# A change to a kernel

A Trainium2 kernel in raw Bass. Each change is traced through the code before it is run; then its result is given, and at the end why.

## The inputs

From the reference program:

~~~python
kernel_name = 'mk_adj_ffn_d1_adj_r2_54eb05'
~~~

The reference program's inputs, by name, type and shape:

~~~text
x: float32 [1354, 256]
adj: float32 [1354, 1354]
L0_gnn_Wq: float32 [256, 2048]
L0_gnn_Wk: float32 [256, 2048]
L0_gnn_Wv: float32 [256, 2048]
L0_gnn_Wout: float32 [2048, 256]
L0_ffn_Wg: float32 [256, 8]
L0_ffn_bg: float32 [8]
L0_ffn_W1: float32 [8, 256, 1024]
L0_ffn_b1: float32 [8, 1024]
L0_ffn_W2: float32 [8, 1024, 256]
L0_ffn_b2: float32 [8, 256]
~~~

## The kernel

This version passes the check below. Parts that the changes do not touch are left out, as marked.

~~~python
from contextlib import ExitStack
import concourse.bass as bass
from concourse import mybir
ALU = mybir.AluOpType
ACT = mybir.ActivationFunctionType
AX = mybir.AxisListType
F32 = mybir.dt.float32
F16 = mybir.dt.float16
I32 = mybir.dt.int32
U32 = mybir.dt.uint32
P = 128
N = 1354
D = 256
H = 8
E = 8
FF = 1024
DT = D // P
FT = FF // P
T = (N + P - 1) // P
TAIL = N - (T - 1) * P
TP = T // 2
NP = T * P
BLOCKS = (2 * N + E * (P - 1)) // P
WIN = N // 8 + 2
PAD = 16
QW = PAD + NP
CH = [(0, 512), (512, 512), (1024, N - 1024)]
PG = [(0, 4), (4, 4), (8, T - 8)]
XR, YR = 4, 4
QUADS = (BLOCKS - 1) // 4
GROUPS = 15
EPS = 1e-5
S_X = 2.0 ** 8
S_W = 2.0 ** 9
S_Q = 2.0 ** 5
S_V = 2.0 ** 8
S_P = 2.0 ** 12
S_H = 2.0 ** 6
S_LOGIT = S_Q * S_Q * 16.0
HALF = 0.5
S_ACC = S_P * S_V
S_G = 2.0 ** 10
assert BLOCKS == 4 * QUADS + 1
MASKED = -1.0e6
class Map:
    def __init__(self, arena):
        self.arena, self.at = arena, 0
    def take(self, cols, dt):
        size = 4 if dt in (F32, I32, U32) else 2
        view = self.arena[:, self.at // 2:(self.at + cols * size) // 2]
        self.at += cols * size
        return view if dt == F16 else view.bitcast(dt)
def build(nc, x, adj, Wq, Wk, Wv, Wout, Wg, bg, W1, b1, W2, b2, out, w_split, yn_rows):
    with ExitStack() as ctx:
        def sb(name, shape, dt):
            return ctx.enter_context(nc.sbuf_tensor(name, shape, dt))
        def sem(name):
            return ctx.enter_context(nc.semaphore(name))
        ARENA = 198528 // 2
# ... lines 60 to 63 left out
        wscale = sb("wscale", [P, 1], F32)
        zero = sb("zero", [P, 1], F32)
# ... lines 66 to 71 left out
        shift = sb("shift", [P, 1], F32)
        act_dummy = sb("act_dummy", [P, 1], F32)
        recip = sb("recip", [P, 1], F32)
        norm = sb("norm", [P, 1], F32)
# ... lines 76 to 78 left out
        rstd = sb("rstd", [P, T], F32)
        m = Map(arena)
        wqkv = [m.take(2 * DT * H * D, F16).rearrange("p (s f n) -> p s f n", s=2, f=DT) for _ in range(3)]
        wk_s, wq_s, wv_s = wqkv
        xnT = m.take(2 * DT * NP, F16).rearrange("p (s f n) -> p s f n", s=2, f=DT)
        vT = m.take(2 * DT * QW, F16).rearrange("p (s f n) -> p s f n", s=2, f=DT)
        kT = m.take(2 * DT * QW, F16).rearrange("p (s f n) -> p s f n", s=2, f=DT)
        at_q = m.at
        qT = m.take(2 * DT * QW, F16).rearrange("p (s f n) -> p s f n", s=2, f=DT)
        m2 = Map(arena)
        m2.at = at_q
        xn = m2.take(T * D, F32).rearrange("p (t d) -> p t d", d=D)
        vo = m.take(2 * T * D, F16).rearrange("p (s t d) -> p s t d", s=2, d=D)
        wo_s = m.take(2 * DT * D, F16).rearrange("p (s f n) -> p s f n", s=2, f=DT)
        wo_in = m.take(DT * D, F32).rearrange("p (f n) -> p f n", f=DT)
        bias = m.take(T * N, F32).rearrange("p (t n) -> p t n", n=N)
        logits = m.take(N, F32)
        prob = m.take(NP, F32)
        probT = m.take(2 * NP, F16).rearrange("p (s n) -> p s n", s=2)
        at_stage = m.at
        stage = m.take(3 * 1024, F32).rearrange("p (s n) -> p s n", s=3)
        assert m.at <= 2 * ARENA, m.at
        split_out = stage[:, 2, :].bitcast(F16).rearrange("p (s n) -> p s n", s=2)
        b1rows = logits[0:E * FT, 0:P]
        ROOM = 9
        late = T - -(-ROOM * 1024 // N)
        w_room = bias[:, late:T, :].rearrange("p t n -> p (t n)")
        w_in = [w_room[:, 1024 * c:1024 * (c + 1)] for c in range(ROOM)] + [stage[:, c, :] for c in range(3)]
        masked = stage[:, 0:2, :].rearrange("p s n -> p (s n)")[:, 0:N]
        f = Map(arena)
        we = f.take(E * 8192, F16).rearrange("p (e n) -> p e n", e=E)
        w1_s = [we[:, :, 2048 * s:2048 * (s + 1)].rearrange("p e (f n) -> p e f n", f=DT) for s in range(2)]
        w2_s = [we[:, :, 4096 + 2048 * s:4096 + 2048 * (s + 1)].rearrange("p e (f n) -> p e f n", f=FT)
                for s in range(2)]
        f_x = f.take(T * 2 * D, F16)
        ynT = f_x.rearrange("p (t s f n) -> p t s f n", t=T, s=2, f=DT)
        xb = f_x[:, 0:XR * 2 * D].rearrange("p (j n) -> p j n", j=XR)
        yb = f_x[:, XR * 2 * D:(XR + YR) * 2 * D].bitcast(F32).rearrange("p (j d) -> p j d", j=YR)
        yn = f.take(T * D, F32).rearrange("p (t d) -> p t d", d=D)
        ynsp = f.take(T * 2 * D, F16).rearrange("p (t s d) -> p t s d", s=2, d=D)
        b2bc = f.take(E * D, F32).rearrange("p (e d) -> p e d", d=D)
        hid = f.take(FF, F32)
        hT = f.take(2 * FF, F16).rearrange("p (s f n) -> p s f n", s=2, f=FT)
        xT = f.take(2 * D, F16).rearrange("p (s f n) -> p s f n", s=2, f=DT)
        w1_lo = yn.rearrange("p t d -> p (t d)").bitcast(F16)[:, 0:2 * 2048].rearrange("p (j f n) -> p j f n", j=2, f=DT)
        row_hot = ynsp.rearrange("p t s d -> p (t s d)")[:, 0:2 * T * P].rearrange("p (k t n) -> p k t n", k=2, t=T)
        block_hot = f.take(2 * T * BLOCKS, F16).rearrange("p (k t j) -> p k t j", k=2, t=T)
        block_id = f.take(2 * T * BLOCKS, F16).rearrange("p (k t j) -> p k t j", k=2, t=T)
        f.at = max(f.at, at_stage)
        wg_sb = f.take(DT * E, F32).rearrange("p (f e) -> p f e", f=DT)
        wg_s = f.take(2 * DT * E, F16).rearrange("p (s f e) -> p s f e", s=2, f=DT)
# ... lines 130 to 168 left out
        jexp = f.take(BLOCKS + 1, F32)
        jword = f.take(QUADS, F32)
        block_expert = f.take(QUADS, I32)
        assert f.at <= 2 * ARENA, f.at
        ps = ctx.enter_context(nc.psum_tensor("ps", [P, 8, 512], F32))
        flat = ps[:, :, :].rearrange("p b n -> p (b n)")
        S_BANK = (6, 7, 5)
        T_BANK, O_BANK = 1, 0
        xt_bank = ps[:, 0, 0:D].bitcast(F16)
        ynT_ps = [ps[:, b, 0:D].bitcast(F16) for b in (4, 5, 1, 2)]
        H_BANK, Y_BANK = 1, 3
        glog_ps = ps[:, 6, 0:T * E].rearrange("p (t e) -> p t e", e=E)
        rank = ps[:, 7, 0:(T + 1) * E].rearrange("p (t e) -> p t e", e=E)
        token_ps, gate_ps = ps[:, 4, 0:BLOCKS], ps[:, 5, 0:BLOCKS]
        names = """consts_ready x_tail_zero x_loaded0 x_loaded b1_loaded stats_done meanvar_done var_done std_done rstd_done
            xn_ready xT_done xT_hi xT_lo b1_done b1_ready w_hi w_lo
            masks_made masks_ready pads_ready prob_pad
            wo_free wo_loaded wo_hi wo_ready proj_done proj_hi proj_lo
            qk_done logits_done chunkmax_done rowmax_ready shift_ready exp_done t_done p_hi p_lo av_done recip_ready norm_ready acc_done
            stage_free piece_loaded0 piece_loaded1 piece_hi piece_scaled piece_split piece_stored
            stats2_done meanvar2_done var2_done std2_done rstd2_done yn_ready ynsp_hi ynsp_lo ynT_done ynT_ready
            gate_in wg_hi wg_lo gate_done glog_ready top8_ready idx_ready idxf_ready gap_ready expgap_ready den_ready gate1_ready
            gate2_ready gate_ready onehot_ready chosen_ready rank_done countsi_ready padi_ready padf_ready ends_ready
            base_e_ready slot_e_ready pick_ready slotf_ready sloti_ready rowi_ready rowf_ready blockf_ready
            row_hot_ready block_hot_ready block_id_ready token_done spare_ready token_ready
            gate_hi gate_lo block_gate_ready slot_gate_done slot_gate_ready
            jcmp_ready jexp_ready jmin_ready block_expert_ready route_ints route_consts
            base_ready yn_stored base_stored b2_loaded experts_ready x_in ex_T ex_x ex_w ex_h gelu_done ex_h_hi ex_h_lo ex_o
            y_sum ys_ready mixed""".split()
        s = {n: sem(n) for n in names}
        w_loaded = [sem(f"w_loaded{c}") for c in range(12)]
        expert_loaded = [sem(f"expert_loaded{e}") for e in range(E)]
        def head_start(h):
            return 169 * h + h // 4, PAD - (2 * h - 8 * (h // 4))
        assert N // 8 == 169 and N % 8 == 2
        PAIR = (4, 6, 2, 0) * 3 + (2, 0, 4)
        def pair(k):
            b = PAIR[k]
            return ps[:, b:b + 2, :].rearrange("p b (j n) -> p (b j) n", j=2)
        def group_io(k, part, c0):
            if k >= 12:
                a, n = PG[k - 12]
                return vo[:, part, a:a + n, :], pair(k)[:, 0:n, :], S_V / (S_Q * S_W)
            buf, q = (kT, qT, vT)[k // 4], k % 4
            rows = buf[:, part, q // 2, bass.ds(c0, 8 * WIN)].rearrange("p (t b) -> p b t", b=8)
            return rows[:, 4 * (q % 2):4 * (q % 2) + 4, :], pair(k)[:, :, 0:WIN], S_Q / (S_X * S_W)
        def col(buf, t):
            return buf[:, bass.ds(t, 1)]
        def sl(buf, t):
            return buf[:, bass.ds(t, 1), :].rearrange("p t n -> p (t n)")
        W1r = W1.rearrange("e k n -> (e k) n")
        W2r = W2.rearrange("e k n -> (e k) n")
        ADJ = [(0, 1), (1, late), (late, T - 1), (T - 1, T)]
        adj_in = [sem(f"adj_in{k}") for k in range(len(ADJ))]
        def experts_of(eng, i, n=5):
            word = eng.value_load(block_expert[0:1, bass.ds(i, 1)], min_val=0, max_val=E ** 6 - 1)
            return [eng.snap((word // E ** u) % E, min_val=0, max_val=E - 1) for u in range(n)]
        def token_rows(dram, view):
            left = N + P - NP
            return ((dram[0:NP, :].rearrange("(t p) d -> p t d", p=P), view), (dram[NP:N + P, :], view[0:left, 0, :]))
        block = ctx.enter_context(nc.Block())
        @block.sync
        def _(sp):
# ... lines 232 to 236 left out
            for c in range(12):
                w, ft, half = (Wk, Wq, Wv)[c // 4], c // 2 % 2, c % 2
                sp.dma_start(w_in[c], w[ft * P:(ft + 1) * P, half * 1024:(half + 1) * 1024]).then_inc(w_loaded[c], 16)
            def wout(h):
                sp.wait_ge(s["wo_free"], h + 1)
                sp.dma_start(wo_in, Wout[bass.ds(h * D, D), :].rearrange("(f p) n -> p f n", p=P)).then_inc(s["wo_loaded"], 16)
            def expert_weights(e):
                for q in range(4):
                    sp.wait_ge(s["stage_free"], e * 4 + q + 1)
                    if q < 2:
                        src = W1r[bass.ds(e * D + q * P, P), :]
                        dst = stage[:, q % 2, :]
                    else:
                        src = W2r[bass.ds(e * FF + (q - 2) * 512, 512), :].rearrange("(f p) n -> p f n", p=P)
                        dst = stage[:, q % 2, :].rearrange("p (f n) -> p f n", n=D)
                    sp.dma_start(dst, src).then_inc(s[f"piece_loaded{q % 2}"], 16)
            wout(0)
            for k, (a, b) in enumerate(ADJ[0:3]):
                if k == 2:
                    sp.wait_ge(s["w_lo"], ROOM)
                sp.dma_start(bias[:, a:b, :], adj[a * P:b * P, :].rearrange("(t p) n -> p t n", p=P)).then_inc(adj_in[k], 16)
            sp.wait_ge(s["masks_made"], 1)
            sp.dma_start(bias[0:TAIL, T - 1, :], adj[(T - 1) * P:N, :]).then_inc(adj_in[3], 16)
            expert_weights(0)
            with sp.Fori(1, H) as h:
                wout(h)
                expert_weights(h)
            sp.wait_ge(s["piece_stored"], 16 * 4 * E)
            sp.dma_start(wg_sb, Wg.rearrange("(f p) e -> p f e", p=P)).then_inc(s["gate_in"], 16)
            sp.dma_start(bgbc, bg.partition_broadcast(P)).then_inc(s["gate_in"], 16)
            def expert_in(e):
                sp.dma_start(we[:, e, :].rearrange("p (k n) -> p k n", k=4), w_split[e * P:(e + 1) * P, :, :]).then_inc(expert_loaded[e], 16)
            def experts_in(es):
                for e in es:
                    sp.wait_ge(expert_loaded[e], 16)
                    sp.sem_inc(s["experts_ready"], 1)
            sp.wait_ge(s["proj_done"], GROUPS * H)
            for e in range(4):
                expert_in(e)
            experts_in(range(4))
            sp.wait_ge(s["qk_done"], 3 * T * H)
            expert_in(4)
            sp.wait_ge(s["ynsp_lo"], T)
            for rows, view in token_rows(yn_rows, ynsp.rearrange("p t s d -> p t (s d)")):
                sp.dma_start(rows, view).then_inc(s["yn_stored"], 16)
            sp.wait_ge(s["acc_done"], T * H + 1)
            sp.dma_start(b2bc, b2.partition_broadcast(P)).then_inc(s["b2_loaded"], 16)
            expert_in(5)
            sp.wait_ge(s["base_ready"], 1)
            for rows, view in token_rows(out, acc[:, :, :]):
                sp.dma_start(rows, view).then_inc(s["base_stored"], 16)
            sp.wait_ge(s["x_in"], 16 * (XR + 1))
            expert_in(6)
            expert_in(7)
            experts_in(range(4, E))
            sp.wait_ge(s["mixed"], 16 * BLOCKS)
        @block.gpsimd
        def _(pool):
            gp = nc.gpsimd
            gp.memset(ident[:], 0.0).then_inc(s["consts_ready"], 1)
            pool.wait_ge(s["consts_ready"], 1)
            gp.affine_select(out=ident[:], in_=ident[:], compare_op=ALU.not_equal, fill=1.0, base=0,
                             pattern=[[-1, P]], channel_multiplier=1).then_inc(s["consts_ready"], 1)
            pool.wait_ge(s["consts_ready"], 2)
            gp.tensor_scalar(ident16[:], ident[:], 1.0, None, ALU.mult).then_inc(s["consts_ready"], 1)
            gp.memset(wscale[:], S_W).then_inc(s["consts_ready"], 1)
            gp.memset(zero[:], 0.0).then_inc(s["consts_ready"], 1)
            gp.memset(prob[:, N:NP], 0.0).then_inc(s["prob_pad"], 1)
            pool.wait_ge(s["w_lo"], ROOM)
            gp.memset(bias[:, T - 1, :], 0.0).then_inc(s["masks_made"], 1)
            pool.wait_ge(s["w_lo"], 12)
            for k, (a, b) in enumerate(ADJ):
                pool.wait_ge(adj_in[k], 16)
                for t in range(a, b):
                    row = bias[:, t, :]
                    gp.tensor_scalar(masked, row, 0.0, HALF * MASKED, ALU.is_equal, ALU.mult).then_inc(s["masks_made"], 1)
                    pool.wait_ge(s["masks_made"], t + 2)
                    gp.tensor_tensor(row, row, masked, ALU.add).then_inc(s["masks_ready"], 1)
                    pool.wait_ge(s["masks_ready"], t + 1)
            pool.wait_ge(s["consts_ready"], 5)
            gp.memset(pool_credit[:], 0.0).then_inc(s["stage_free"], 2)
            with pool.Fori(0, E) as e:
                for q in range(4):
                    n = e * 4 + q
                    src = stage[:, q % 2, :]
                    pool.wait_ge(s[f"piece_loaded{q % 2}"], 32 * e + 16 * (q // 2) + 16)
                    gp.tensor_tensor(src, src, wscale[:].to_broadcast([P, 1024]), ALU.mult).then_inc(s["piece_scaled"], 1)
                    pool.wait_ge(s["piece_scaled"], n + 1)
                    gp.tensor_tensor(split_out[:, 0, :], src, zero[:].to_broadcast([P, 1024]), ALU.add).then_inc(s["piece_hi"], 1)
                    pool.wait_ge(s["piece_hi"], n + 1)
                    gp.tensor_tensor(split_out[:, 1, :], src, split_out[:, 0, :], ALU.subtract).then_inc(s["stage_free"], 1)
                    pool.wait_ge(s["stage_free"], n + 3)
                    a, c = 2 * (q // 2), (q % 2) * 1024
                    dst = w_split[bass.ds(e * P, P), a:a + 2, c:c + 1024]
                    gp.dma_start(dst, split_out).then_inc(s["piece_stored"], 16)
                    pool.wait_ge(s["piece_stored"], 16 * n + 16)
            pool.wait_ge(s["piece_stored"], 16 * 4 * E)
            gp.iota(iota_i, pattern=[[1, P]], base=0, channel_multiplier=0).then_inc(s["route_ints"], 1)
            gp.iota(jb_i, pattern=[[P, BLOCKS + 1]], base=0, channel_multiplier=0).then_inc(s["route_ints"], 1)
# ... lines 336 to 341 left out
            gp.memset(onesr, 1.0).then_inc(s["route_consts"], 1)
            pool.wait_ge(s["route_ints"], 7)
            gp.tensor_scalar(iota_f, iota_i, 1.0, None, ALU.mult).then_inc(s["route_consts"], 1)
            gp.tensor_scalar(jb_f, jb_i, 1.0, None, ALU.mult).then_inc(s["route_consts"], 1)
# ... lines 346 to 348 left out
            gp.affine_select(out=tri, in_=tri, compare_op=ALU.is_ge, fill=0.0, base=-1,
                             pattern=[[1, P]], channel_multiplier=-1).then_inc(s["route_consts"], 1)
            pool.wait_ge(s["route_consts"], 7)
            gp.tensor_tensor(ids[:, 0:T], ids[:, 0:T], rowok[:, :, 0], ALU.mult).then_inc(s["route_consts"], 1)
            def gather(j):
                gp.indirect_dma_start(xb[:, j % XR, :], None, yn_rows[:, :],
                                      bass.IndirectOffsetOnAxis(ap=token[:, j:j + 1], axis=0)).then_inc(s["x_in"], 16)
            pool.wait_ge(s["token_ready"], 1)
            pool.wait_ge(s["yn_stored"], 32)
            pool.wait_ge(s["gate_done"], 1)
            for j in range(XR):
                if j > 0:
                    pool.wait_ge(s["x_in"], 16 * j)
                gather(j)
            for j in range(BLOCKS):
                if j + XR < BLOCKS:
                    pool.wait_ge(s["ex_T"], j + 1)
                    pool.wait_ge(s["x_in"], 16 * (j + XR))
                    gather(j + XR)
                pool.wait_ge(s["ys_ready"], j + 1)
                if j == 0:
                    pool.wait_ge(s["base_stored"], 32)
                else:
                    pool.wait_ge(s["mixed"], 16 * j)
                gp.indirect_dma_start(out[:, :], bass.IndirectOffsetOnAxis(ap=token[:, j:j + 1], axis=0), yb[:, j % YR, :], None,
                                      compute_op=ALU.add).then_inc(s["mixed"], 16)
        @block.scalar
        def _(act):
            A = nc.scalar
            def copy(dst, src, scale):
                return A.activation(dst, src, ACT.Copy, scale=scale)
            def weights_hi(chunks):
                for c in chunks:
                    act.wait_ge(w_loaded[c], 16)
                    copy(wqkv[c // 4][:, 0, (c // 2) % 2, (c % 2) * 1024:(c % 2 + 1) * 1024], w_in[c], S_W).then_inc(s["w_hi"], 1)
            weights_hi(range(2))
            act.wait_ge(s["var_done"], 1)
            A.activation(std[:], std[:], ACT.Sqrt).then_inc(s["std_done"], 1)
            act.wait_ge(s["consts_ready"], 5)
            A.activation(act_dummy[:], zero[:], ACT.Exp)
            weights_hi(range(2, 3))
            for k in range(TP + 1):
                w = 2 * P if k < TP else P
                act.wait_ge(s["xT_done"], k + 1)
                copy(xnT[:, 0, :, 2 * P * k:2 * P * k + w], ps[:, k, 0:2 * w].rearrange("p (f n) -> p f n", f=DT), S_X
                     ).then_inc(s["xT_hi"], 1)
            def probs(h, t):
                i = h * T + t
                act.wait_ge(s["shift_ready"], i + 1)
                A.activation(prob[:, 0:N], logits, ACT.Exp, bias=shift[:], scale=1.0 / HALF,
                             accum_out=col(sums, t)).then_inc(s["exp_done"], 1)
            def probs_hi(i):
                for g_, (c0, k) in enumerate(PG):
                    act.wait_ge(s["t_done"], 3 * i + g_ + 1)
                    copy(probT[:, 0, c0 * P:(c0 + k) * P], ps[:, T_BANK + g_, 0:k * P], S_P).then_inc(s["p_hi"], 1)
            def head(h, first=False, last=False):
                _, c0 = head_start(h)
                for k in range(GROUPS):
                    if k == 4 and first:
                        weights_hi(range(8, 12))
                    if k == 8:
                        act.wait_ge(s["wo_loaded"], 16 * h + 16)
                        copy(wo_s[:, 0, :, :], wo_in, S_W).then_inc(s["wo_hi"], 1)
                    if k == 12:
                        probs(h, 0)
                    act.wait_ge(s["proj_done"], GROUPS * h + k + 1)
                    dst, src, scale = group_io(k, 0, c0)
                    copy(dst, src, scale).then_inc(s["proj_hi"], 1)
                with act.Fori(0, T - 1) as t:
                    i = h * T + t
                    probs_hi(i)
                    probs(h, t + 1)
                if last:
                    act.wait_ge(s["var2_done"], 1)
                    A.activation(std[:, 0:T - 1], std[:, 0:T - 1], ACT.Sqrt).then_inc(s["std2_done"], 1)
                probs_hi(h * T + T - 1)
            weights_hi(range(3, 8))
            head(0, first=True)
            with act.Fori(1, H - 1) as h:
                head(h)
            act.wait_ge(s["gate_in"], 32)
            copy(wg_s[:, 0, :, :], wg_sb, S_W).then_inc(s["wg_hi"], 1)
            head(H - 1, last=True)
            for t in range(T + 2):
                if t == 5:
                    act.wait_ge(s["var2_done"], 2)
                    A.activation(std[:, T - 1:T], std[:, T - 1:T], ACT.Sqrt).then_inc(s["std2_done"], 1)
                    A.activation(act_dummy[:], zero[:], ACT.Exp)
                if t < T:
                    act.wait_ge(s["yn_ready"], t + 1)
                    copy(ynsp[:, t, 0, :], yn[:, t, :], S_X).then_inc(s["ynsp_hi"], 1)
                if t >= 2:
                    act.wait_ge(s["ynT_done"], t - 1)
                    copy(ynT[:, t - 2, :, :, :].rearrange("p s f n -> p (s f n)"), ynT_ps[(t - 2) % 4], 1.0).then_inc(s["ynT_ready"], 1)
            act.wait_ge(s["gap_ready"], 1)
            A.activation(expgap, gap, ACT.Exp).then_inc(s["expgap_ready"], 1)
            A.activation(act_dummy[:], zero[:], ACT.Gelu)
            def gelu(j, e):
                for ft in range(FT):
                    if ft % 4 == 0:
                        act.wait_ge(s["ex_h"], 2 * j + ft // 4 + 1)
                        act.wait_ge(s["ex_h_lo"], 2 * j + ft // 4 + 1)
                    last = A.activation(hid[:, ft * P:(ft + 1) * P], flat[:, 512 * H_BANK + ft * P:512 * H_BANK + (ft + 1) * P],
                                        ACT.Gelu, bias=b1T[:, bass.ds(e * FT + ft, 1)], scale=1.0 / (S_X * S_W))
                    if ft % 4 == 3:
                        last.then_inc(s["gelu_done"], 1)
            act.wait_ge(s["block_expert_ready"], 1)
            gelu(0, experts_of(A, 0)[0])
            with act.Fori(0, QUADS) as i:
# ... lines 458 to 461 left out
        def _(dve):
            V = nc.vector
            def row_stats(tag, t):
                return V.bn_stats(stats[:, t, :], acc[:, t, :]).then_inc(s["stats%s_done" % tag], 1)
            def row_vars(tag, a, b, eps):
                dve.wait_ge(s["stats%s_done" % tag], b)
                for t in range(a, b):
                    V.bn_aggr(meanvar[:, t, :], stats[:, t, :]).then_inc(s["meanvar%s_done" % tag], 1)
                dve.wait_ge(s["meanvar%s_done" % tag], b)
                V.tensor_scalar(std[:, a:b], meanvar[:, a:b, 1], eps, None, ALU.add).then_inc(s["var%s_done" % tag], 1)
            def row_scales(tag, a, b, n):
                dve.wait_ge(s["std%s_done" % tag], n)
                V.reciprocal(rstd[:, a:b], std[:, a:b]).then_inc(s["rstd%s_done" % tag], 1)
                dve.wait_ge(s["rstd%s_done" % tag], n)
            def normalise(dst, t):
                return V.tensor_scalar(dst[:, t, :], acc[:, t, :], meanvar[:, t, 0:1], rstd[:, t:t + 1], ALU.subtract, ALU.mult)
            V.memset(acc[:, T - 1, :], 0.0).then_inc(s["x_tail_zero"], 1)
            for t in range(T):
                if t == 0:
                    dve.wait_ge(s["x_loaded0"], 16)
                if t == TP:
                    dve.wait_ge(s["x_loaded"], 32)
                row_stats("", t)
            row_vars("", 0, T, EPS)
            row_scales("", 0, T, 1)
            for t in range(T):
                normalise(xn, t).then_inc(s["xn_ready"], 1)
            for k in range(TP + 1):
                w = 2 * P if k < TP else P
                dve.wait_ge(s["xT_hi"], k + 1)
                V.scalar_tensor_tensor(xnT[:, 1, :, 2 * P * k:2 * P * k + w], ps[:, k, 0:2 * w].rearrange("p (f n) -> p f n", f=DT),
                                       S_X, xnT[:, 0, :, 2 * P * k:2 * P * k + w], ALU.mult, ALU.subtract).then_inc(s["xT_lo"], 1)
            def weights_lo(chunks):
                for c in chunks:
                    w = wqkv[c // 4][:, :, (c // 2) % 2, (c % 2) * 1024:(c % 2 + 1) * 1024]
                    dve.wait_ge(s["w_hi"], c + 1)
                    V.scalar_tensor_tensor(w[:, 1, :], w_in[c], S_W, w[:, 0, :], ALU.mult, ALU.subtract).then_inc(s["w_lo"], 1)
            def row_logits(h, t, c):
                i = h * T + t
                c0, w = CH[c]
                dve.wait_ge(s["qk_done"], 3 * i + c + 1)
                if c == 0:
                    dve.wait_ge(s["masks_ready"], t + 1)
                V.scalar_tensor_tensor(logits[:, c0:c0 + w], ps[:, S_BANK[c], 0:w], HALF / S_LOGIT,
                                       bias[:, bass.ds(t, 1), c0:c0 + w].rearrange("p t n -> p (t n)"),
                                       ALU.mult, ALU.add).then_inc(s["logits_done"], 1)
            def row_max(h, t, c):
                c0, w = CH[c]
                dve.wait_ge(s["logits_done"], 3 * (h * T + t) + c + 1)
                V.tensor_reduce(chunkmax[:, c:c + 1], logits[:, c0:c0 + w], AX.X, ALU.max).then_inc(s["chunkmax_done"], 1)
            def row_shift(h, t):
                i = h * T + t
                dve.wait_ge(s["chunkmax_done"], 3 * i + 3)
                V.tensor_reduce(col(rowmax, t), chunkmax[:, 0:3], AX.X, ALU.max).then_inc(s["rowmax_ready"], 1)
                dve.wait_ge(s["rowmax_ready"], i + 1)
                V.tensor_scalar(shift[:], col(rowmax, t), -1.0 / HALF, None, ALU.mult).then_inc(s["shift_ready"], 1)
            def probs_lo(i, g_):
                c0, k = PG[g_]
                dve.wait_ge(s["p_hi"], 3 * i + g_ + 1)
                V.scalar_tensor_tensor(probT[:, 1, c0 * P:(c0 + k) * P], ps[:, T_BANK + g_, 0:k * P], S_P,
                                       probT[:, 0, c0 * P:(c0 + k) * P], ALU.mult, ALU.subtract).then_inc(s["p_lo"], 1)
            def gather_rows(h, t):
                i = h * T + t
                V.reciprocal(recip[:], col(sums, t)).then_inc(s["recip_ready"], 1)
                dve.wait_ge(s["recip_ready"], i + 1)
                V.scalar_tensor_tensor(norm[:], col(rowmax, t), 0.5 * HALF * MASKED, recip[:], ALU.is_gt, ALU.mult).then_inc(s["norm_ready"], 1)
                dve.wait_ge(s["norm_ready"], i + 1)
                dve.wait_ge(s["av_done"], i + 1)
                V.scalar_tensor_tensor(sl(acc, t), ps[:, O_BANK, 0:D], norm[:], sl(acc, t), ALU.mult, ALU.add).then_inc(s["acc_done"], 1)
            def expert_inputs(t):
                if t < T:
                    normalise(yn, t).then_inc(s["yn_ready"], 1)
                if t >= 1:
                    dve.wait_ge(s["ynsp_hi"], t)
                    V.scalar_tensor_tensor(ynsp[:, t - 1, 1, :], yn[:, t - 1, :], S_X, ynsp[:, t - 1, 0, :],
                                           ALU.mult, ALU.subtract).then_inc(s["ynsp_lo"], 1)
            def tile(h, t):
                i = h * T + t
# ... lines 540 to 550 left out
            def head(h, first=False, last=False):
                _, c0 = head_start(h)
                for k in range(GROUPS):
                    if k == 4 and first:
                        weights_lo(range(8, 12))
                        dve.wait_ge(s["xn_ready"], T)
                        V.tensor_scalar(acc[:, :, :], acc[:, :, :], S_ACC, None, ALU.mult).then_inc(s["acc_done"], 1)
                    if k == 8:
                        dve.wait_ge(s["wo_hi"], h + 1)
                        V.scalar_tensor_tensor(wo_s[:, 1, :, :], wo_in, S_W, wo_s[:, 0, :, :], ALU.mult, ALU.subtract).then_inc(s["wo_free"], 1)
                    if k == 12:
                        for c in range(3):
                            row_logits(h, 0, c)
                            row_max(h, 0, c)
                        row_shift(h, 0)
                    dve.wait_ge(s["proj_hi"], GROUPS * h + k + 1)
                    hi, src, scale = group_io(k, 0, c0)
                    lo, _, _ = group_io(k, 1, c0)
                    V.scalar_tensor_tensor(lo, src, scale, hi, ALU.mult, ALU.subtract).then_inc(s["proj_lo"], 1)
                if last:
                    tile(h, 0)
                with dve.Fori(1 if last else 0, T - 1) as t:
                    tile(h, t)
                    if last:
                        V.bn_stats(sl(stats, t - 1), sl(acc, t - 1)).then_inc(s["stats2_done"], 1)
                if last:
                    dve.wait_ge(s["acc_done"], T * H)
                    row_stats("2", T - 2)
                    row_vars("2", 0, T - 1, EPS * S_ACC * S_ACC)
                    for g_ in range(3):
                        probs_lo(h * T + T - 1, g_)
                    row_scales("2", 0, T - 1, 1)
                    for t in range(5):
                        expert_inputs(t)
                    gather_rows(h, T - 1)
                    dve.wait_ge(s["acc_done"], T * H + 1)
                    row_stats("2", T - 1)
                    row_vars("2", T - 1, T, EPS * S_ACC * S_ACC)
                    for t in range(5, T - 1):
                        expert_inputs(t)
                    row_scales("2", T - 1, T, 2)
                    for t in range(T - 1, T + 1):
                        expert_inputs(t)
                else:
                    for g_ in range(3):
                        probs_lo(h * T + T - 1, g_)
                    gather_rows(h, T - 1)
            V.memset(dve_credit[:, 0:1], 0.0).then_inc(s["wo_free"], 1)
            weights_lo(range(4))
            dve.wait_ge(s["b1_done"], 1)
            V.tensor_copy(b1T[:], ps[:, 6, 0:E * FT]).then_inc(s["b1_ready"], 1)
            V.memset(qT[:, :, :, PAD + N - 8:QW], 0.0).then_inc(s["pads_ready"], 1)
            V.memset(vT[:, :, :, PAD + N - 8:QW], 0.0).then_inc(s["pads_ready"], 1)
# ... lines 604 to 608 left out
            dve.wait_ge(s["wg_hi"], 1)
            V.scalar_tensor_tensor(wg_s[:, 1, :, :], wg_sb, S_W, wg_s[:, 0, :, :], ALU.mult, ALU.subtract).then_inc(s["wg_lo"], 1)
            head(H - 1, last=True)
            dve.wait_ge(s["gate_done"], 1)
# ... lines 613 to 617 left out
            dve.wait_ge(s["top8_ready"], T)
            V.tensor_tensor(gap, top8[:, :, 1], top8[:, :, 0], ALU.subtract).then_inc(s["gap_ready"], 1)
            for t in range(T):
                V.max_index(idx8[:, t, :], top8[:, t, :], glog[:, t, :]).then_inc(s["idx_ready"], 1)
# ... lines 622 to 625 left out
            for k in range(2):
                V.tensor_tensor(one[:, k, :, :], iota_f[:, 0:E].unsqueeze(1).to_broadcast([P, T, E]),
                                idxf[:, :, k:k + 1].to_broadcast([P, T, E]), ALU.is_equal).then_inc(s["onehot_ready"], 1)
            dve.wait_ge(s["onehot_ready"], 2)
            V.tensor_tensor(chosen[:, 0:T, :], one[:, 0, :, :], one[:, 1, :, :], ALU.add).then_inc(s["chosen_ready"], 1)
# ... lines 631 to 644 left out
            dve.wait_ge(s["ends_ready"], 1)
            V.tensor_tensor(base, ends, padf, ALU.subtract).then_inc(s["base_e_ready"], 1)
            dve.wait_ge(s["base_e_ready"], 1)
            V.tensor_tensor(slot_e, rank[:, 0:T, :], base.unsqueeze(1).to_broadcast([P, T, E]), ALU.add).then_inc(s["slot_e_ready"], 1)
            dve.wait_ge(s["slot_e_ready"], 1)
            V.tensor_tensor(pick, one, slot_e.unsqueeze(1).to_broadcast([P, 2, T, E]), ALU.mult).then_inc(s["pick_ready"], 1)
            dve.wait_ge(s["pick_ready"], 1)
            V.tensor_reduce(slotf, pick, AX.X, ALU.add).then_inc(s["slotf_ready"], 1)
# ... lines 653 to 659 left out
            dve.wait_ge(s["yn_stored"], 32)
            V.tensor_tensor(blockf, slotf, rowf, ALU.subtract).then_inc(s["blockf_ready"], 1)
            dve.wait_ge(s["blockf_ready"], 1)
            for k in range(2):
                V.tensor_tensor(block_hot[:, k, :, :], jb_f[:, 0:BLOCKS].unsqueeze(1).to_broadcast([P, T, BLOCKS]),
                                blockf[:, k, :].unsqueeze(2).to_broadcast([P, T, BLOCKS]), ALU.is_equal).then_inc(s["block_hot_ready"], 1)
            for k in range(2):
                if k == 0:
                    dve.wait_ge(s["block_hot_ready"], 2)
                V.tensor_tensor(block_id[:, k, :, :], block_hot[:, k, :, :],
                                ids[:, 0:T].unsqueeze(2).to_broadcast([P, T, BLOCKS]), ALU.mult).then_inc(s["block_id_ready"], 1)
            for k in range(2):
                for t in range(T):
                    V.tensor_scalar(row_hot[:, k, t, :], iota_f, rowf[:, k, t:t + 1], None, ALU.is_equal).then_inc(s["row_hot_ready"], 1)
            V.tensor_tensor(jcmp[0:1, :, :], jb_f[0:1, :].unsqueeze(2).to_broadcast([1, BLOCKS + 1, E]),
                            ends[0:1, :].unsqueeze(1).to_broadcast([1, BLOCKS + 1, E]), ALU.is_ge).then_inc(s["jcmp_ready"], 1)
            dve.wait_ge(s["token_done"], 1)
            V.scalar_tensor_tensor(spare, token_ps, 0.0, ids[:, T:T + 1].to_broadcast([P, BLOCKS]), ALU.is_equal, ALU.mult
# ... lines 678 to 693 left out
            dve.wait_ge(s["gate2_ready"], 1)
            V.tensor_tensor(gate, gate, rowok[:, :, 0].unsqueeze(1).to_broadcast([P, 2, T]), ALU.mult).then_inc(s["gate_ready"], 1)
            dve.wait_ge(s["gate_ready"], 1)
            V.tensor_scalar(gate_s[:, 0, :, :], gate, S_G, None, ALU.mult).then_inc(s["gate_hi"], 1)
            dve.wait_ge(s["gate_hi"], 1)
            V.scalar_tensor_tensor(gate_s[:, 1, :, :], gate, S_G, gate_s[:, 0, :, :], ALU.mult, ALU.subtract).then_inc(s["gate_lo"], 1)
            dve.wait_ge(s["gate_lo"], 1)
            for a in range(2):
                for k in range(2):
                    V.tensor_tensor(block_gate[:, a, k, :, :], block_hot[:, k, :, :],
                                    gate_s[:, a, k, :].unsqueeze(2).to_broadcast([P, T, BLOCKS]), ALU.mult).then_inc(s["block_gate_ready"], 1)
            def x_parts(j):
                dve.wait_ge(s["ex_T"], j + 1)
                V.tensor_copy(xT.rearrange("p s f n -> p (s f n)"), xt_bank).then_inc(s["ex_x"], 1)
            def w1_low(j, place, e):
                dve.wait_ge(s["experts_ready"], e + 1)
                V.tensor_copy(w1_lo[:, place, :, :].rearrange("p f n -> p (f n)"), w1_s[1][:, bass.ds(e, 1), :, :].rearrange("p e f n -> p (e f n)")
                              ).then_inc(s["ex_w"], 1)
            def h_parts(j):
                for half in range(2):
                    src = hid[:, 512 * half:512 * (half + 1)]
                    hi, lo = (hT[:, k, 4 * half:4 * half + 4, :].rearrange("p f n -> p (f n)") for k in range(2))
                    dve.wait_ge(s["gelu_done"], 2 * j + half + 1)
                    V.tensor_scalar(hi, src, S_H, None, ALU.mult).then_inc(s["ex_h_hi"], 1)
                    dve.wait_ge(s["ex_h_hi"], 2 * j + half + 1)
                    V.scalar_tensor_tensor(lo, src, S_H, hi, ALU.mult, ALU.subtract).then_inc(s["ex_h_lo"], 1)
            def y_rows(j, place, e, ring_used=True):
                if ring_used:
                    dve.wait_ge(s["mixed"], 16 * (j - YR + 1))
                dve.wait_ge(s["ex_o"], j + 1)
                V.scalar_tensor_tensor(yb[:, place, :], ps[:, Y_BANK, 0:D], 1.0 / (S_H * S_W), sl(b2bc, e),
                                       ALU.mult, ALU.add).then_inc(s["y_sum"], 1)
                dve.wait_ge(s["y_sum"], j + 1)
                V.tensor_scalar(yb[:, place, :], yb[:, place, :], col(slot_gate, j), None, ALU.mult).then_inc(s["ys_ready"], 1)
            def quad(i, first=False, last=False):
                e = experts_of(V, i, 6)
                for u in range(4):
                    j = 4 * i + u + 1
                    if not (last and u == 3):
                        x_parts(j + 1)
                        w1_low(j + 1, u % 2, e[u + 2])
                    y_rows(j - 1, u % YR, e[u], not first)
                    h_parts(j)
                if last:
                    y_rows(j, 4 % YR, e[4])
# ... lines 739 to 756 left out
        def _(pe):
            M = nc.tensor
            def three(dst, lhs, rhs, start, stop):
                for n, (a, b) in enumerate(((0, 0), (0, 1), (1, 0))):
                    last = M.matmul(dst, lhs(a), rhs(b), start=start and n == 0, stop=stop and n == 2)
                return last
            def transposed(src, ready, done):
                for k in range(TP + 1):
                    tiles = 2 if k < TP else 1
                    for j in range(tiles):
                        pe.wait_ge(ready, 2 * k + j + 1)
                        for ft in range(DT):
                            last = M.transpose(ps[:, k, (ft * tiles + j) * P:(ft * tiles + j + 1) * P],
                                               src[:, 2 * k + j, ft * P:(ft + 1) * P], ident[:])
                    last.then_inc(done, 1)
            pe.wait_ge(s["consts_ready"], 3)
            transposed(xn, s["xn_ready"], s["xT_done"])
            pe.wait_ge(s["b1_loaded"], 16)
            M.transpose(ps[:, 6, 0:E * FT], b1rows, ident[0:E * FT, 0:E * FT]).then_inc(s["b1_done"], 1)
            def project(h, k, first=False):
                w, dst_dt, half = (wk_s, wq_s, wv_s)[k // 4], k // 2 % 2, k % 2
                t0, _ = head_start(h)
                if first and k % 4 == 0:
                    pe.wait_ge(s["w_lo"], k + 4)
                if k >= 4:
                    pe.wait_ge(s["proj_lo"], GROUPS * h + k - 3)
                elif not first and k < 2:
                    pe.wait_ge(s["logits_done"], 3 * T * h)
                elif not first:
                    pe.wait_ge(s["acc_done"], T * h + 1)
                dst = pair(k)
                for j in range(4):
                    b = 4 * half + j
                    for ft in range(DT):
                        last = three(dst[:, j, 0:WIN], lambda a: w[:, a, ft, b * D + dst_dt * P:b * D + (dst_dt + 1) * P],
                                     lambda c: xnT[:, c, ft, bass.ds(t0, WIN)], ft == 0, ft == DT - 1)
                last.then_inc(s["proj_done"], 1)
            def project_out(h, k):
                if k < 14:
                    pe.wait_ge(s["proj_lo"], GROUPS * h + 12)
                else:
                    pe.wait_ge(s["logits_done"], 3 * T * h + 3)
                dst = pair(k)
                c0, n = PG[k - 12]
                for j in range(n):
                    at = PAD + (c0 + j) * P
                    for ft in range(DT):
                        last = three(dst[:, j, 0:D], lambda a: vT[:, a, ft, at:at + P], lambda c: wo_s[:, c, ft, :],
                                     ft == 0, ft == DT - 1)
                last.then_inc(s["proj_done"], 1)
            def scores(h, t, c, first=False):
                c0, w = CH[c]
                if not first:
                    pe.wait_ge(s["logits_done"], 3 * (h * T + t) + c - 2)
                at = t * P + PAD
                for ft in range(DT):
                    last = three(ps[:, S_BANK[c], 0:w], lambda a: qT[:, a, ft, bass.ds(at, P)] if not first else qT[:, a, ft, PAD:PAD + P],
                                 lambda b: kT[:, b, ft, PAD + c0:PAD + c0 + w], ft == 0, ft == DT - 1)
                last.then_inc(s["qk_done"], 1)
            def transposes(h, t, g_, rows=P):
                i = h * T + t
                if g_ == 0:
                    pe.wait_ge(s["exp_done"], i + 1)
                c0, n = PG[g_]
                for j in range(n):
                    last = M.transpose(ps[:, T_BANK + g_, j * P:j * P + rows], prob[0:rows, (c0 + j) * P:(c0 + j + 1) * P],
                                       ident[0:rows, 0:rows])
                last.then_inc(s["t_done"], 1)
            def attend(h, t):
                i = h * T + t
                pe.wait_ge(s["acc_done"], i + 1)
                for g_, (c0, n) in enumerate(PG):
                    pe.wait_ge(s["p_lo"], 3 * i + g_ + 1)
                    for c in range(c0, c0 + n):
                        k = P if c < T - 1 else TAIL
                        last = three(ps[:, O_BANK, 0:D], lambda a: probT[0:k, a, c * P:(c + 1) * P],
                                     lambda b: vo[0:k, b, c, :], c == 0, c == T - 1)
                last.then_inc(s["av_done"], 1)
            pe.wait_ge(s["xT_lo"], TP + 1)
            def head(h, first=False, last=False):
                for k in range(2, 12):
                    project(h, k, first)
                pe.wait_ge(s["proj_lo"], GROUPS * h + 10)
                for c in range(3):
                    scores(h, 0, c, first=True)
                pe.wait_ge(s["wo_free"], h + 2)
                for k in range(12, 15):
                    project_out(h, k)
                with pe.Fori(0, T - 1) as t:
                    scores(h, t + 1, 0)
                    scores(h, t + 1, 1)
                    pe.wait_ge(s["proj_lo"], GROUPS * h + GROUPS)
                    for g_ in range(3):
                        transposes(h, t, g_)
                    scores(h, t + 1, 2)
                    attend(h, t)
                if not last:
                    project(h + 1, 0)
                for g_ in range(3):
                    transposes(h, T - 1, g_, TAIL)
                if not last:
                    project(h + 1, 1)
                attend(h, T - 1)
            project(0, 0, True)
            pe.wait_ge(s["b1_ready"], 1)
            pe.wait_ge(s["pads_ready"], 2)
            project(0, 1, True)
# ... lines 864 to 896 left out
            def block_T(j, place, first=False):
                pe.wait_ge(s["x_in"], 16 * (j + 1))
                if not first:
                    pe.wait_ge(s["ex_x"], j)
                for q in range(2 * DT):
                    last = M.transpose(xt_bank[:, q * P:(q + 1) * P], xb[:, place, q * P:(q + 1) * P], ident16[:])
                last.then_inc(s["ex_T"], 1)
            def w1_part(e, place, a, k, ft):
                if a == 1 and place is not None:
                    return w1_lo[:, place, k, ft * P:(ft + 1) * P]
                return w1_s[a][:, bass.ds(e, 1), k, ft * P:(ft + 1) * P].rearrange("p e n -> p (e n)")
# ... lines 908 to 921 left out
            def block_O(j, e, first=False):
                if not first:
                    pe.wait_ge(s["y_sum"], j)
                for ft in range(FT):
                    if ft % 4 == 0:
                        pe.wait_ge(s["ex_h_lo"], 2 * j + ft // 4 + 3)
                    last = three(ps[:, Y_BANK, 0:D], lambda a: hT[:, a, ft, :],
                                 lambda b: w2_s[b][:, bass.ds(e, 1), ft, :].rearrange("p e n -> p (e n)"), ft == 0, ft == FT - 1)
                last.then_inc(s["ex_o"], 1)
            def quad(i, first=False, last=False):
                e = experts_of(M, i)
                for u in range(4):
                    j = 4 * i + u + 1
                    block_H(j, e[u + 1], (u + 1) % 2)
                    if not (last and u == 3):
                        block_T(j + 1, (u + 2) % XR)
                    block_O(j - 1, e[u], first and u == 0)
                if last:
                    block_O(j, e[4])
# ... lines 941 to 955 left out
_INS = ["x", "adj", "L0_gnn_Wq", "L0_gnn_Wk", "L0_gnn_Wv", "L0_gnn_Wout", "L0_ffn_Wg", "L0_ffn_bg",
        "L0_ffn_W1", "L0_ffn_b1", "L0_ffn_W2", "L0_ffn_b2"]
def kernel(**inputs):
# ... lines 959 to 964 left out
    for name in _INS:
        a = _np.ascontiguousarray(inputs[name])
        arrays[f"in_{name}_dram"] = a
        args.append(nc.dram_tensor(f"in_{name}_dram", a.shape, _mybir.dt.from_np(a.dtype), kind="ExternalInput").ap())
    args.append(nc.dram_tensor("out_0_dram", (N + P, D), F32, kind="ExternalOutput").ap())
    args.append(nc.dram_tensor("w_split_dram", (E * P, 4, 2048), F16, kind="Internal").ap())
    args.append(nc.dram_tensor("yn_rows_dram", (N + P, 2 * D), F16, kind="Internal").ap())
# ... lines 972 to 975 left out
~~~

## The check

Each version is built for the chip and then run in the instruction-level simulator with its race detector on. The run must end, and the outputs must be finite and agree with the reference within bounds. A version can fail by a data race, a semaphore race, a deadlock, NaN or inf, wrong values, a read of memory that it has not written, or a refusal by the build. The simulator fills memory that was never written with NaN and refuses most reads of bytes that still belong to an earlier tile. The race detector takes semaphore waits and drains, with what follows from them, as order. Queue order serves between TensorE's matmuls and transposes, except in the row-tile case below; on another engine it does not order a compute instruction's write after an earlier compute instruction's read, whatever the distance. It also counts as data races, when nothing orders them, two engines on one PSUM bank and 32-partition quadrant, reads included; two matmuls from different row tiles of one tiling mode into one bank and quadrant; and two Pool instructions in which different Q7 cores both read or both write the same 16 partitions, the cores being counted from each operand's start partition. A wait on an engine's compute instruction covers its earlier compute instructions. Most reads of SBUF or PSUM bytes last written under another tensor's name are refused, padding included.

## Change 1, to the kernel above

~~~diff
--- before.py
+++ after.py
@@ -91,6 +91,7 @@
         vo = m.take(2 * T * D, F16).rearrange("p (s t d) -> p s t d", s=2, d=D)
         wo_s = m.take(2 * DT * D, F16).rearrange("p (s f n) -> p s f n", s=2, f=DT)
         wo_in = m.take(DT * D, F32).rearrange("p (f n) -> p f n", f=DT)
+        at_bias = m.at
         bias = m.take(T * N, F32).rearrange("p (t n) -> p t n", n=N)
         logits = m.take(N, F32)
         prob = m.take(NP, F32)
@@ -104,9 +105,13 @@
         late = T - -(-ROOM * 1024 // N)
         w_room = bias[:, late:T, :].rearrange("p t n -> p (t n)")
         w_in = [w_room[:, 1024 * c:1024 * (c + 1)] for c in range(ROOM)] + [stage[:, c, :] for c in range(3)]
+        POOL_CHUNK = 2
+        def w_split_part(c, part):
+            return wqkv[c // 4][:, part, c // 2 % 2, (c % 2) * 1024:(c % 2 + 1) * 1024]
         masked = stage[:, 0:2, :].rearrange("p s n -> p (s n)")[:, 0:N]
         f = Map(arena)
         we = f.take(E * 8192, F16).rearrange("p (e n) -> p e n", e=E)
+        we_end = f.at
         w1_s = [we[:, :, 2048 * s:2048 * (s + 1)].rearrange("p e (f n) -> p e f n", f=DT) for s in range(2)]
         w2_s = [we[:, :, 4096 + 2048 * s:4096 + 2048 * (s + 1)].rearrange("p e (f n) -> p e f n", f=FT)
                 for s in range(2)]
@@ -181,7 +186,7 @@
         rank = ps[:, 7, 0:(T + 1) * E].rearrange("p (t e) -> p t e", e=E)
         token_ps, gate_ps = ps[:, 4, 0:BLOCKS], ps[:, 5, 0:BLOCKS]
         names = """consts_ready x_tail_zero x_loaded0 x_loaded b1_loaded stats_done meanvar_done var_done std_done rstd_done
-            xn_ready xT_done xT_hi xT_lo b1_done b1_ready w_hi w_lo
+            xn_ready xT_done xT_hi xT_lo b1_done b1_ready w_hi w_lo w_scaled w_lo_pool
             masks_made masks_ready pads_ready prob_pad
             wo_free wo_loaded wo_hi wo_ready proj_done proj_hi proj_lo
             qk_done logits_done chunkmax_done rowmax_ready shift_ready exp_done t_done p_hi p_lo av_done recip_ready norm_ready acc_done
@@ -253,7 +258,7 @@
             wout(0)
             for k, (a, b) in enumerate(ADJ[0:3]):
                 if k == 2:
-                    sp.wait_ge(s["w_lo"], ROOM)
+                    sp.wait_ge(s["w_lo"], ROOM - 1)
                 sp.dma_start(bias[:, a:b, :], adj[a * P:b * P, :].rearrange("(t p) n -> p t n", p=P)).then_inc(adj_in[k], 16)
             sp.wait_ge(s["masks_made"], 1)
             sp.dma_start(bias[0:TAIL, T - 1, :], adj[(T - 1) * P:N, :]).then_inc(adj_in[3], 16)
@@ -274,6 +279,9 @@
             for e in range(4):
                 expert_in(e)
             experts_in(range(4))
+            used = -(-(we_end - at_bias) // (4 * N))
+            sp.wait_ge(s["logits_done"], 3 * (T * (H - 1) + used))
+            expert_in(7)
             sp.wait_ge(s["qk_done"], 3 * T * H)
             expert_in(4)
             sp.wait_ge(s["ynsp_lo"], T)
@@ -287,7 +295,6 @@
                 sp.dma_start(rows, view).then_inc(s["base_stored"], 16)
             sp.wait_ge(s["x_in"], 16 * (XR + 1))
             expert_in(6)
-            expert_in(7)
             experts_in(range(4, E))
             sp.wait_ge(s["mixed"], 16 * BLOCKS)
         @block.gpsimd
@@ -302,9 +309,13 @@
             gp.memset(wscale[:], S_W).then_inc(s["consts_ready"], 1)
             gp.memset(zero[:], 0.0).then_inc(s["consts_ready"], 1)
             gp.memset(prob[:, N:NP], 0.0).then_inc(s["prob_pad"], 1)
-            pool.wait_ge(s["w_lo"], ROOM)
+            pool.wait_ge(s["w_hi"], POOL_CHUNK + 1)
+            gp.tensor_tensor(w_in[POOL_CHUNK], w_in[POOL_CHUNK], wscale[:].to_broadcast([P, 1024]), ALU.mult).then_inc(s["w_scaled"], 1)
+            pool.wait_ge(s["w_scaled"], 1)
+            gp.tensor_tensor(w_split_part(POOL_CHUNK, 1), w_in[POOL_CHUNK], w_split_part(POOL_CHUNK, 0), ALU.subtract).then_inc(s["w_lo_pool"], 1)
+            pool.wait_ge(s["w_lo"], ROOM - 1)
             gp.memset(bias[:, T - 1, :], 0.0).then_inc(s["masks_made"], 1)
-            pool.wait_ge(s["w_lo"], 12)
+            pool.wait_ge(s["w_lo"], 11)
             for k, (a, b) in enumerate(ADJ):
                 pool.wait_ge(adj_in[k], 16)
                 for t in range(a, b):
@@ -380,13 +391,11 @@
             def weights_hi(chunks):
                 for c in chunks:
                     act.wait_ge(w_loaded[c], 16)
-                    copy(wqkv[c // 4][:, 0, (c // 2) % 2, (c % 2) * 1024:(c % 2 + 1) * 1024], w_in[c], S_W).then_inc(s["w_hi"], 1)
+                    copy(w_split_part(c, 0), w_in[c], S_W).then_inc(s["w_hi"], 1)
             weights_hi(range(2))
             act.wait_ge(s["var_done"], 1)
             A.activation(std[:], std[:], ACT.Sqrt).then_inc(s["std_done"], 1)
-            act.wait_ge(s["consts_ready"], 5)
-            A.activation(act_dummy[:], zero[:], ACT.Exp)
-            weights_hi(range(2, 3))
+            weights_hi(range(2, 4))
             for k in range(TP + 1):
                 w = 2 * P if k < TP else P
                 act.wait_ge(s["xT_done"], k + 1)
@@ -422,7 +431,9 @@
                     act.wait_ge(s["var2_done"], 1)
                     A.activation(std[:, 0:T - 1], std[:, 0:T - 1], ACT.Sqrt).then_inc(s["std2_done"], 1)
                 probs_hi(h * T + T - 1)
-            weights_hi(range(3, 8))
+            act.wait_ge(s["consts_ready"], 5)
+            A.activation(act_dummy[:], zero[:], ACT.Exp)
+            weights_hi(range(4, 8))
             head(0, first=True)
             with act.Fori(1, H - 1) as h:
                 head(h)
@@ -493,9 +504,10 @@
                                        S_X, xnT[:, 0, :, 2 * P * k:2 * P * k + w], ALU.mult, ALU.subtract).then_inc(s["xT_lo"], 1)
             def weights_lo(chunks):
                 for c in chunks:
-                    w = wqkv[c // 4][:, :, (c // 2) % 2, (c % 2) * 1024:(c % 2 + 1) * 1024]
-                    dve.wait_ge(s["w_hi"], c + 1)
-                    V.scalar_tensor_tensor(w[:, 1, :], w_in[c], S_W, w[:, 0, :], ALU.mult, ALU.subtract).then_inc(s["w_lo"], 1)
+                    if c != POOL_CHUNK:
+                        dve.wait_ge(s["w_hi"], c + 1)
+                        V.scalar_tensor_tensor(w_split_part(c, 1), w_in[c], S_W, w_split_part(c, 0), ALU.mult, ALU.subtract
+                                               ).then_inc(s["w_lo"], 1)
             def row_logits(h, t, c):
                 i = h * T + t
                 c0, w = CH[c]
@@ -777,11 +789,14 @@
                 w, dst_dt, half = (wk_s, wq_s, wv_s)[k // 4], k // 2 % 2, k % 2
                 t0, _ = head_start(h)
                 if first and k % 4 == 0:
-                    pe.wait_ge(s["w_lo"], k + 4)
+                    pe.wait_ge(s["w_lo"], k + 3)
+                    pe.wait_ge(s["w_lo_pool"], 1)
                 if k >= 4:
                     pe.wait_ge(s["proj_lo"], GROUPS * h + k - 3)
                 elif not first and k < 2:
                     pe.wait_ge(s["logits_done"], 3 * T * h)
+                elif not first and k == 2:
+                    pe.wait_ge(s["p_lo"], 3 * T * h)
                 elif not first:
                     pe.wait_ge(s["acc_done"], T * h + 1)
                 dst = pair(k)
~~~

### Trace

1. Hunks in order.
 - `at_bias = m.at`, `we_end = f.at`: two numbers, no space taken.
 - `POOL_CHUNK = 2`, `w_split_part(c, part)`: names the fp16 part of chunk c.
 - Semaphores `w_scaled`, `w_lo_pool` added.
 - SP: the wait before the third adjacency DMA becomes `w_lo` 8. `expert_in(7)` moves to after a wait on `logits_done`.
 - Pool: two `tensor_tensor` on `w_in[2]` and `wscale` into wqkv chunk 2. The `w_lo` waits become 8 and 11.
 - ACT: `consts_ready` wait and dummy Exp move to after the xT copies, and chunk 3 is converted earlier.
 - DVE: `weights_lo` skips chunk 2.
 - PE: waits `w_lo` k+3 plus `w_lo_pool`; k == 2 of later heads waits `p_lo`.

2. Addresses. T = 11, NP = 1408, QW = 1424. wqkv ends at 49152, xnT at 60416, vT at 71808, kT at 83200, qT at 94592, vo at 105856, wo_s at 107904, wo_in at 109952 = `at_bias`. bias takes 11*5416 and ends at 169528. `we` is 8*16384, so `we_end` = 131072. Expert 7 is bytes 114688 to 131072, wholly inside bias.

3. Is expert 7 loaded while bias is still read? `used` = ceil(21120/5416) = 4, and rows 0 to 3 end at 131616. The wait is 3*(77+4) = 243. In head 7, `row_logits(7, 3, 2)` increments `logits_done` to 3*80+3 = 243, the last DVE read of row 3. `late` = 11 - 7 = 4, so the weight staging does not touch these rows. The Pool mask writes to them precede those reads through `masks_ready`. SP has already waited for `piece_stored` 512, so w_split is complete. `expert_loaded[7]` is its own semaphore, waited in `experts_in(range(4, E))`. The 243 wait comes before `qk_done` 264 and nothing it needs depends on SP's later work. It closes.

4. `w_lo` numbering. DVE now counts chunks 0, 1, 3, 4, ..., 11 as 1, 2, 3, 4, ..., 11. PE k = 0 waits 3 (chunks 0, 1, 3) and `w_lo_pool` for 2; k = 4 waits 7 (through chunk 7); k = 8 waits 11. The high part of chunk 2 is covered as well, since DVE waited `w_hi` 4 for chunk 3. These match.

5. Can SP overwrite `w_in[2]` before Pool reads it? The DMA into `bias[4:10]` waits only `w_lo` 8, which does not name Pool's part. The eighth increment is chunk 8, issued in `weights_lo(range(8, 12))` at k == 4 of head 0. Before that DVE waited `proj_hi` 4, ACT waited `proj_done` 4, and PE's `project(0, 0, True)` waited `pe.wait_ge(s["w_lo_pool"], 1)`. The order follows by that chain. Pool's memset of row 10 and its use of `masked` over stage (`w_lo` 11, chunks 9 to 11) are later still.

6. PE k == 2, h = 1: `PAIR[2]` = 2, banks 2 and 3. These held transposes of groups 1 and 2. `p_lo` 33 is DVE's last low part of tile i = 10 in head 0, after its `p_hi` wait, so both readers of banks 2 and 3 are finished. Bank 0, which `gather_rows` may still read, is not touched. k = 3 uses banks 0 and 1 and still waits `acc_done` 12 through the `elif not first`. For h = 7 the wait is 231, reached at the end of head 6. ACT's new writes to kT follow `proj_done`, which follows all earlier scores in PE order. This closes too.

7. Deadlock at the start. ACT does chunks 0 and 1, Sqrt after `var_done`, then chunks 2 and 3 on `w_loaded`, then the xT copies. Pool's wait on `w_hi` 3 needs only ACT. DVE's `weights_lo(range(4))` needs `w_hi` 4. PE's xT transposes need `consts_ready` 3, which Pool raises before it blocks. No cycle.

8. The new Pool instructions. Operand forms match the existing piece split (fp32 times broadcast `wscale`, then fp32 minus fp16 into fp16), all in SBUF, so they are legal. For `w_in[2]`: `pool.wait_ge(s["w_hi"], 3)` covers the ACT read and, through ACT's `w_loaded[2]` wait, the DMA. The second instruction waits `w_scaled` 1, which orders it after the first.

9. Who writes `wscale`, and what orders the new read after it? The writer is `gp.memset(wscale[:], S_W).then_inc(s["consts_ready"], 1)`, the fourth increment. Pool's last wait on its own work before the new multiply is `pool.wait_ge(s["consts_ready"], 2)`, issued ahead of that memset. After it come ident16, wscale, zero and the prob pad, then only the `w_hi` 3 wait. No Pool wait for `consts_ready` 4 or more precedes the read; the one for 5 stands much later, before `pool_credit`.

10. Does `w_hi` 3 imply it? In the old order it did: ACT executed `act.wait_ge(s["consts_ready"], 5)` before `weights_hi(range(2, 3))`. The change moves that wait below the xT copies and leaves `weights_hi(range(2, 4))` ahead of it. ACT's chain to the third `w_hi` is now `w_loaded[0..2]` and `var_done`. `var_done` comes from DVE's statistics, which wait `x_loaded0` and `x_loaded`. The weight DMAs shown wait on nothing. PE's `consts_ready` 3 wait would not reach the fourth increment and does not feed `w_hi` 3 either. Lines 232 to 236 of SP are left out; the printed lines give no edge from them to the `wscale` memset.

11. Could Pool queue order serve? The check takes waits and drains as order and, between compute instructions, grants queue order only to TensorE's matmuls and transposes, except in the row-tile case. The GPSIMD page of the Trainium skill says that an instruction's completion does not hold back the next Pool instruction. There each core handles its own 16 partitions in both operations, so silicon may well give the right value, but that is not an order from a semaphore. Two Pool instructions (zero, prob pad) lie between writer and reader; distance is no wait. Elsewhere the kernel places a wait at each such spot, such as `consts_ready` 1 between the ident memset and `affine_select` on the same partitions. So write and read of `wscale` remain unordered.

12. ACT's moved dummy Exp reads `zero` after its wait, and the earlier conversions use immediate scales, so ACT has no matching gap.

13. Weighing. Expert 7's load, the `w_lo` counts, the SP overwrite and the PSUM reuse all close. The open item is the read of `wscale` in the first added Pool multiply, unordered against its memset once ACT's `consts_ready` wait moved. It is met early and does not depend on timing for a detector. Values would probably be right, so the forecast is a data race. The doubt left is whether the detector accepts a Pool read after a write two instructions earlier.

Verdict before the run: it fails with a data race (chance of passing: 25 in 100).

### Result

The version failed with a data race.

~~~text
RaceCondition: Single-core race (core 0)
READ(wscale) without proper synchronization with prior op WRITE(wscale) which is Pool instruction #9, but this READ is only synchronized with Pool instructions through #7.
Prior Instruction I-191 :  PL Memset out=[dt.float32@wscale_set:[[1, 128], [1, 1]]] mode=Const constant=1140850688  update:S[consts_ready]++1
Current Instruction I-195 :  PL TensorTensor wait:S[w_hi]>=3 out=[dt.float32@arena_set+34952:[[49632, 128], [1, 1024]]] in=[dt.float32@arena_set+34952:[[49632, 128], [1, 1024]], dt.float32@wscale_set:[[1, 128], [0, 1024]]] op=AluOpType.mult  update:S[w_scaled]++1
~~~

## Trying a fix

Steps 9 to 11 found this fault. I-191 is the `wscale` memset; constant 1140850688 is the fp32 pattern of 512. I-195 is the first added multiply, waiting only for `w_hi` 3. Synchronization reaches Pool #7, short of the memset, #9. It needs Pool's own `consts_ready` wait.

~~~diff
--- before.py
+++ after.py
@@ -310,4 +310,5 @@
             gp.memset(zero[:], 0.0).then_inc(s["consts_ready"], 1)
             gp.memset(prob[:, N:NP], 0.0).then_inc(s["prob_pad"], 1)
+            pool.wait_ge(s["consts_ready"], 5)
             pool.wait_ge(s["w_hi"], POOL_CHUNK + 1)
             gp.tensor_tensor(w_in[POOL_CHUNK], w_in[POOL_CHUNK], wscale[:].to_broadcast([P, 1024]), ALU.mult).then_inc(s["w_scaled"], 1)
~~~

The wait for 5 covers the `wscale` memset, the fourth increment, before the multiply reads it. All five increments come from earlier Pool instructions, so the wait cannot deadlock, and no sixth is printed. No count or address moves. The remaining risk is a second fault that the first one hid, in the early `expert_in(7)` or the `p_lo` wait; both close in steps 3 and 6. Chance of passing: 88 in 100.

The patched version passed the check.

The run confirms that Pool's wait for `consts_ready` 5 removes the report and that no second fault was hidden; the patched version was not run on a chip. The patch cures the missing order. Count 4 is the memset's own, so 5 also holds the multiply back for the `zero` memset. "It needs Pool's own `consts_ready` wait": ACT's wait put back before `w_hi` 3 would also order the read, but would undo that move.

## Why change 1 failed

The deciding rule comes from the check: Pool queue order does not make this read follow the write; a wait or a drain must. In the earlier kernel the first `wscale` read stood in the piece loop, behind `pool.wait_ge(s["consts_ready"], 5)`.

The Trainium skill's GPSIMD page names stale reads where a different core wrote the partitions. Here each core reads the scale that it wrote itself. By that page a chip is likely unharmed; not run.

The trace in hindsight. The forecast of a data race was right. Steps 9 and 10 hold and decided it. Step 13 puts the write two instructions earlier; as step 11 says, two instructions lie between, so it is the third one back. The pass of the patched version agrees with the recounts: `we_end` 131072 against rows 0 to 3 ending at 131616, 243 for `logits_done`, chunk 8 as the eighth `w_lo`, `p_lo` 33. Step 10 rested partly on the left-out SP lines, and the message bears it out. The result settles the doubt in step 13: the checker does not accept that distance as order.

To carry over. When a change adds a read of a constant, or moves a wait on that constant's semaphore, check that before each read some wait or drain, on the reading engine or through another engine, still covers the constant's own write.
